# A change to a kernel

A Trainium2 kernel in raw Bass for eight cores. Each change is traced through the code before it is run; then its result is given, and at the end why.

## The inputs

From the reference program:

~~~python
kernel_name = 'mk_seq_postln_d1_jaxref_1024_c0ec82'
~~~

The reference program's inputs, by name, type and shape, before any split over the cores:

~~~text
L0_attn_resid: float32 [8, 4096, 1024]
L0_attn_W_Q: float32 [1024, 16, 64]
L0_attn_W_K: float32 [1024, 8, 64]
L0_attn_W_V: float32 [1024, 8, 64]
L0_attn_W_out: float32 [64, 16, 1024]
L0_attn_b_out: float32 [1024]
L0_ffn_wqkv: float32 [2, 1024, 1536]
L0_ffn_q_scale: float32 [2, 64]
L0_ffn_k_scale: float32 [2, 64]
L0_ffn_wo: float32 [2, 512, 1024]
L0_ffn_ln_g: float32 [2, 1024]
L0_ffn_ln_b: float32 [2, 1024]
L0_ffn_w1: float32 [2, 1024, 5460]
L0_ffn_b1: float32 [2, 5460]
L0_ffn_w2: float32 [2, 2730, 1024]
L0_ffn_b2: float32 [2, 1024]
~~~

## The kernel

This version passes the check below. Parts that the changes do not touch are left out, as marked.

~~~python
import numpy as np
import ml_dtypes
from contextlib import ExitStack
import concourse.bass as bass
import concourse.mybir as mybir
from concourse.bass_utils import run_bass_kernel_spmd
F32 = mybir.dt.float32
BF16 = mybir.dt.bfloat16
AF = mybir.ActivationFunctionType
ALU = mybir.AluOpType
T = 4096
D = 1024
NC = 8
QB = 512
NQB = T // QB
EPS = 1e-5
XW = 4160
XO = 64
# ... lines 19 to 32 left out
        return [(4 * b + 1, 128, 384, 128, 128), (4 * b + 3, 384, 128, 0, 0)]
    return [(4 * b + 2, 256, 256, 256, 256)]
def p1_first_col(b, s):
    return 256 if s == 4 * b + 2 else 0
def p1_plan():
    steps, start = [], []
    for b in range(NQB):
        start.append(len(steps))
# ... lines 41 to 75 stand in the diff
    sems = []
    def sem(n):
        sems.append(nc.alloc_semaphore(name="p1_" + n))
        return sems[-1]
    wq_s = en(nc.sbuf_tensor("a_wq", [128, NC, D], BF16))
    wk_s = en(nc.sbuf_tensor("a_wk", [128, NC, 512], BF16))
    wv_s = en(nc.sbuf_tensor("a_wv", [128, NC, 512], BF16))
    wo_s = en(nc.sbuf_tensor("a_wo", [128, NC, D], BF16))
    bo_s = en(nc.sbuf_tensor("a_bo", [128, D], F32))
    kt = en(nc.sbuf_tensor("a_kt", [128, 4, T], BF16))
    vt = en(nc.sbuf_tensor("a_vt", [128, T // 128, 4, 192], BF16))
    qt = en(nc.sbuf_tensor("a_qt", [128, 8, 512], BF16))
# ... lines 88 to 98 stand in the diff
    ps_s = [en(nc.psum_tensor(f"a_pss{i}", [128, 2, 512], F32)) for i in range(2)]
    ps_z = [en(nc.psum_tensor(f"a_psz{i}", [128, 512], F32)) for i in range(2)]
    ps_f = [en(nc.psum_tensor(f"a_psf{i}", [128, 512], F32)) for i in range(2)]
    w_in = [sem(f"w_in{i}") for i in range(4)]
    bo_in = sem("bo_in")
    x_in = [sem(f"x_in{i}") for i in range(2)]
    xr_in = [sem(f"xr_in{i}") for i in range(4)]
    x1_out = [sem(f"x1_out{i}") for i in range(4)]
    xt_out = sem("xt_out")
# ... lines 108 to 112 left out
    z_copied = sem("z_copied")
    den_ln = sem("den_ln")
    den_inv = sem("den_inv")
    zt_done = sem("zt_done")
    f_done = sem("f_done")
    f_free = sem("f_free")
    y_var = sem("y_var")
    y_ln = sem("y_ln")
    y_rstd = sem("y_rstd")
# ... lines 122 to 130 stand in the diff
    for g, (b, p, s) in enumerate(steps):
# ... lines 132 to 137 stand in the diff
    for it in units:
# ... lines 139 to 152 stand in the diff
        @blk.gpsimd
        def _(g):
            def load_x(tile):
                if tile >= 2:
                    g.wait_ge(f_done, unit_done("AT", (tile - 2) // 4, (tile - 2) % 4))
                g.dma_start(xin[:, tile % 2, :], dr["resid"][tile * 128:(tile + 1) * 128, :]
                            ).then_inc(x_in[tile % 2], 16)
            def add_bias(b, i):
# ... lines 161 to 164 left out
            g.dma_start(wk_s[:, :, :], dr["wk"]).then_inc(w_in[0], 16)
# ... lines 166 to 168 left out
            g.dma_start(wv_s[:, :, :], dr["wv"]).then_inc(w_in[1], 16)
            for c in range(0, NC, 2):
                g.dma_start(wq_s[:, c:c + 2, :], dr["wq"][:, c:c + 2, :]).then_inc(w_in[2], 16)
            load_x(4)
            load_x(5)
            for c in range(0, NC, 2):
                g.dma_start(wo_s[:, c:c + 2, :], dr["wo"][:, c:c + 2, :]).then_inc(w_in[3], 16)
            g.wait_ge(bo_in, 16)
            for b in range(NQB + 1):
                if b >= 1:
                    for i in range(4):
                        add_bias(b - 1, i)
                for tile in range(4 * b + 6, min(4 * b + 10, 4 * NQB)):
                    load_x(tile)
        @blk.sync
        def _(sy):
            sy.dma_start(bo_s[:, :], dr["bout"]).then_inc(bo_in, 16)
# ... lines 186 to 210 stand in the diff
        @blk.tensor
        def _(t):
# ... lines 213 to 222 stand in the diff
                    for c in range(NC):
                        inst = t.transpose(out[:, :].bitcast(BF16)[:, c * 128:(c + 1) * 128],
                                           xin[:, tile % 2, c * 128:(c + 1) * 128],
                                           ident_bf[:, :])
                elif kind == "CT":
# ... lines 228 to 261 stand in the diff
                    t.wait_ge(e_done, g - 1)
                if s == 0:
                    t.wait_ge(f_free, unit_done("Q", b, p))
                    if p == 0:
                        t.wait_ge(f_free, unit_done("K", b, 3))
                parts = p1_step_parts(b, s)
                masked = [q for q in parts if q[4] is not None]
                for n, (k, q0, w, c0, _m) in enumerate(parts):
                    for h in range(2):
                        inst = t.matmul(ps_s[g % 2][:, h, c0:c0 + w],
# ... lines 272 to 274 left out
                for n, (_k, _q, _w, _c, m) in enumerate(masked):
                    for h in range(2):
                        inst = t.matmul(ps_s[g % 2][:, h, m:m + 128], ident_bf[:, :], mk[:, :],
                                        start=False, stop=(n == len(masked) - 1),
                                        skip_group_check=True)
                inst.then_inc(s_done, 1)
            def values(g):
                b, p, s = steps[g]
                pi = 8 * b + p
                t.wait_ge(e_done, g + 1)
                if s == 0:
# ... lines 286 to 292 stand in the diff
                        inst = t.matmul(ps_z[h][:, q0:q0 + w],
                                        vt[:, k, p // 2, h * 64:h * 64 + 128],
                                        pt[:, g % 4, h, c0:c0 + w],
                                        start=(s == 0 and n == 0),
                                        stop=(s == n_st(b) - 1), skip_group_check=True)
                inst.then_inc(pv_done, 1)
            for u in first_units:
                unit(*u)
# ... lines 301 to 318 stand in the diff
                s.wait_ge(y_var, n + 1)
                s.activation(mv[:, i, 2:3], mv[:, i, 2:3], AF.Ln).then_inc(y_ln, 1)
                s.wait_ge(y_ln, n + 1)
                s.activation(mv[:, i, 3:4], mv[:, i, 2:3], AF.Exp, scale=-0.5
                             ).then_inc(y_rstd, 1)
            for it in range(last_it + 4):
                if it < NG:
                    b, p, si = steps[it]
# ... lines 327 to 332 left out
                for pi in range(8 * NQB):
                    if pair_last[pi] + 3 == it:
                        den(pi)
                for (b, i), at in w_tile_it.items():
                    if at + 1 == it:
                        rstd(b, i)
        @blk.vector
        def _(v):
            own = Count(v_own)
            def unit_out(kind, b, i):
                n = unit_no[kind, b, i]
                src = ps_f[n % 2]
                v.wait_ge(f_done, n + 1)
                if kind == "AT":
                    if i == 0 and b >= 1:
                        v.wait_ge(f_done, unit_done("Q", b - 1, 7))
                    v.tensor_copy(xT[:, :, i * 128:(i + 1) * 128],
                                  src[:, :].bitcast(BF16).rearrange("p (c j) -> p c j", c=NC)
                                  ).then_inc(f_free, 1)
                elif kind == "CT":
                    half = 2 * b + i // 2
                    if i % 2 == 0 and half >= 1:
                        v.wait_ge(xt_out, 16 * half)
                    v.tensor_copy(xs[:, :, (i % 2) * 128:(i % 2) * 128 + 128],
                                  src[:, :].bitcast(BF16).rearrange("p (c j) -> p c j", c=NC)
                                  ).then_inc(f_free, 1)
                elif kind == "K":
                    v.tensor_copy(kt[:, i, b * 512:(b + 1) * 512], src[:, :]).then_inc(f_free, 1)
                elif kind == "V":
# ... lines 362 to 365 left out
                    ).then_inc(f_free, 1)
                elif kind == "Q":
                    if b >= 1:
                        v.wait_ge(s_done, pair_last[8 * (b - 1) + i] + 1)
                    v.tensor_copy(qt[:, i, :], src[:, :]).then_inc(f_free, 1)
                else:
                    tile, h = i // 2, i % 2
                    v.wait_ge(res_set, 4 * b + tile + 1)
                    v.tensor_tensor(y[:, tile, h * 512:(h + 1) * 512], src[:, :],
                                    y[:, tile, h * 512:(h + 1) * 512], ALU.add
                                    ).then_inc(f_free, 1)
                    v.wait_ge(f_free, n + 1)
                    v.bn_stats(st[:, tile, h * 6:h * 6 + 6], y[:, tile, h * 512:(h + 1) * 512]
                               ).then_inc(v_own, 1)
                    own.val += 1
                    if h == 1:
                        v.wait_ge(v_own, own.val)
                        v.bn_aggr(mv[:, tile, 0:2], st[:, tile, :]).then_inc(v_own, 1)
                        own.val += 1
                        v.wait_ge(v_own, own.val)
# ... lines 386 to 419 stand in the diff
                for pi in range(8 * NQB):
                    if pair_last[pi] + 2 == it:
                        z_copy(pi)
                for (b, i), at in w_tile_it.items():
                    if at + 3 == it:
                        normalize(b, i)
    ctx.close()
# ... lines 427 to 442 left out
def p2_plan():
    steps, start = [], []
    for tb in range(NQB):
        start.append(len(steps))
        for p in range(4):
            for s in range(5 if tb else 3):
                steps.append((tb, p, s))
    start.append(len(steps))
    units = {}
    def new_block(tb):
        return ([("QK", tb, m) for m in range(8)] + [("V", tb, i) for i in range(4)]
                + [("SS", tb, 0)] + [("IB", tb, m) for m in (0, 4, 1, 5, 2, 6, 3, 7)])
    for tb in range(NQB):
        qk = [("QK", tb + 1, m) for m in range(8)] if tb + 1 < NQB else []
        rest = new_block(tb + 1)[8:] if tb + 1 < NQB else []
        wo = [("W", tb - 1, i) for i in range(8)] if tb else []
        if rest and wo:
            order = (qk + [rest[0], wo[0], rest[1], wo[1], rest[4], rest[2], wo[2], rest[3], wo[3]]
                     + [rest[5], wo[4], rest[6], wo[5], rest[7], wo[6], rest[8], wo[7]] + rest[9:])
        elif rest:
            order = qk + rest[:2] + [rest[4]] + rest[2:4] + rest[5:]
        else:
            order = wo
        weight = {"QK": 8, "V": 8, "SS": 8, "IB": 1, "W": 4}
        total = sum(weight[u[0]] for u in order)
        first = 5 if not rest else 0
        n, run = start[tb + 1] - start[tb] - first, 0
        for u in order:
            units.setdefault(start[tb] + first + (run * n) // total, []).append(u)
            run += weight[u[0]]
    for i in range(8):
        units.setdefault(start[NQB] + 5 + i // 2, []).append(("W", NQB - 1, i))
    return steps, start, units, new_block(0)
def p2_inner_attention(nc, dr, layer, x_in_d, xT_d, x_out_d, ident_bf, mk_i):
    ctx = ExitStack()
    en = ctx.enter_context
    L = str(layer)
    sems = []
    def sem(n):
        sems.append(nc.alloc_semaphore(name=f"p2{L}_{n}"))
        return sems[-1]
    sb = lambda n, shape, dt: en(nc.sbuf_tensor(f"b{L}_{n}", shape, dt))
# ... lines 485 to 489 left out
    xs = sb("xs", [128, 2, NC, 512], BF16)
# ... lines 491 to 501 left out
    zc = sb("zc", [128, 2, 512], F32)
    rd = sb("rd", [128, 512], F32)
    zt = sb("zt", [128, 2, 4, 512], BF16)
    xr = sb("xr", [128, 4, D], F32)
    ps_s = [en(nc.psum_tensor(f"b{L}_pss{i}", [128, 2, 512], F32)) for i in range(2)]
    ps_z = [en(nc.psum_tensor(f"b{L}_psz{i}", [128, 512], F32)) for i in range(2)]
# ... lines 508 to 522 left out
    f_done = sem("f_done")
# ... lines 524 to 532 left out
    z_copied = sem("z_copied")
    den_ln = sem("den_ln")
    den_inv = sem("den_inv")
    zt_done = sem("zt_done")
    steps, start, units, first_units = p2_plan()
    NG = len(steps)
    last_it = max(max(units), NG + 4)
    n_st = lambda tb: 5 if tb else 3
    pair_last = [start[tb] + (p + 1) * n_st(tb) - 1 for tb in range(NQB) for p in range(4)]
    pv_at = {}
    for g, (tb, p, s) in enumerate(steps):
        pv_at.setdefault(g + 2, []).append(g)
    order = first_units + [u for it in sorted(units) for u in units[it]]
    unit_no = {u: i for i, u in enumerate(order)}
    qk_count = {u: i + 1 for i, u in enumerate(u for u in order if u[0] == "QK")}
    out_count = {u: i + 1 for i, u in enumerate(u for u in order if u[0] != "QK")}
    def out_of(kind, tb, i):
        return out_count[kind, tb, i]
    def unit_done(kind, tb, i):
        return unit_no[kind, tb, i] + 1
    with nc.Block() as blk:
        @blk.gpsimd
        def _(g):
            def fold(tb):
                g.wait_ge(tab_in[tb % 2], 16 * (tb // 2 + 1))
                for i in range(4):
                    g.tensor_scalar(tabs[:, tb % 2, i, :], tabs[:, tb % 2, i, :], sc[:, i:i + 1],
                                    None, ALU.mult).then_inc(tab_set, 1)
            def rotate(tb, m):
# ... lines 562 to 565 left out
                g.tensor_tensor(sh[:, n % 2, :], sh[:, n % 2, :], tabs[:, tb % 2, side + 1, :],
                                ALU.mult).then_inc(sh_sin, 1)
# ... lines 568 to 581 left out
            for tb in range(NQB):
# ... lines 583 to 586 left out
        def _(sy):
            def load_x(tb):
                if tb >= 2:
                    sy.wait_ge(f_done, max(unit_done("V", tb - 2, 3), unit_done("QK", tb - 2, 7)))
                c0 = XO + tb * 512
                sy.dma_start(xs[:, tb % 2, 0:4, :],
                             xT_d[0:512, c0:c0 + 512].rearrange("(c p) j -> p c j", p=128)
                             ).then_inc(x_in[tb % 2], 16)
                sy.dma_start(xs[:, tb % 2, 4:8, :],
                             xT_d[512:1024, c0 - 1:c0 + 511]
# ... lines 597 to 602 left out
            def load_res(tb, i):
                t0 = 1 + (4 * tb + i) * 128
                if tb >= 1:
                    sy.wait_ge(x_out[i], 16 * tb)
                sy.dma_start(xr[:, i, :], x_in_d[t0:t0 + 128, :]).then_inc(xr_in[i], 16)
# ... lines 608 to 616 left out
            for tb in range(NQB):
                if tb >= 1:
                    for i in range(4):
                        t0 = 1 + (4 * (tb - 1) + i) * 128
                        sy.wait_ge(f_out, out_of("W", tb - 1, 2 * i + 1))
                        sy.dma_start(x_out_d[t0:t0 + 128, :], xr[:, i, :]).then_inc(x_out[i], 16)
                if tb + 2 < NQB:
# ... lines 624 to 628 left out
            for i in range(4):
                t0 = 1 + (4 * (NQB - 1) + i) * 128
                sy.wait_ge(f_out, out_of("W", NQB - 1, 2 * i + 1))
                sy.dma_start(x_out_d[t0:t0 + 128, :], xr[:, i, :]).then_inc(x_out[i], 16)
            for i in range(4):
                sy.wait_ge(x_out[i], 16 * NQB)
        @blk.tensor
        def _(t):
            def unit(kind, tb, i):
                n = unit_no[kind, tb, i]
                out = ps_f[n % 2]
                if n >= 2:
                    before = order[n - 2]
                    if before[0] == "QK":
                        t.wait_ge(qf_set, qk_count[before])
                    else:
                        t.wait_ge(f_out, out_count[before])
                if kind in ("QK", "V"):
                    t.wait_ge(x_in[tb % 2], 32 * (tb // 2 + 1))
                if kind == "QK":
                    t.wait_ge(wq_in, 64)
                    for c in range(NC):
                        inst = t.matmul(out[:, :], w_s[:, c, i * 128:(i + 1) * 128],
                                        xs[:, tb % 2, c, :], start=(c == 0), stop=(c == NC - 1))
                elif kind == "V":
                    t.wait_ge(wv_in, 32)
                    for c in range(NC):
                        inst = t.matmul(out[:, :], xs[:, tb % 2, c, i * 128:(i + 1) * 128],
                                        w_s[:, c, 1024:1536], start=(c == 0), stop=(c == NC - 1))
                elif kind == "SS":
                    t.wait_ge(con_in, 48)
                    for m in range(8):
                        t.wait_ge(sq_set, 8 * tb + m + 1)
                        inst = t.matmul(out[:, :], sel[:, m, :], sq[:, m, :],
                                        start=(m == 0), stop=(m == 7))
                elif kind == "IB":
                    t.wait_ge(inv_zero, 1)
                    t.wait_ge(inv_set, tb + 1)
                    inst = t.matmul(out[:, :], selb[:, i, :], inv[:, :], start=True, stop=True)
                else:
                    t.wait_ge(wo_in, 32)
                    t.wait_ge(zt_done, 8 * (tb + 1))
                    tile, h = i // 2, i % 2
                    for c in range(4):
                        inst = t.matmul(out[:, :], zt[:, tb % 2, c, tile * 128:(tile + 1) * 128],
                                        wo_s[:, c, h * 512:(h + 1) * 512],
                                        start=(c == 0), stop=(c == 3))
                inst.then_inc(f_done, 1)
            def key_tile(tb, k):
                return (tb * 4 + k - 4) % 12
            def scores(g):
                tb, p, s = steps[g]
# ... lines 681 to 684 left out
                parts = p2_step_parts(tb, s)
                for n, (k, q0, w, _m, _a) in enumerate(parts):
                    slot, c0 = key_tile(tb, k), p2_column(tb, s, n, q0)
                    for h in range(2):
                        t.matmul(ps_s[g % 2][:, h, c0:c0 + w],
# ... lines 690 to 693 left out
                for n, (_k, q0, _w, m, a) in enumerate(parts):
                    for h in range(2):
                        inst = t.matmul(ps_s[g % 2][:, h, m:m + 128], ident_bf[:, :], mk_i[:, a, :],
                                        start=False, stop=(n == len(parts) - 1),
                                        skip_group_check=True)
                inst.then_inc(s_done, 1)
            def values(g):
                tb, p, s = steps[g]
                pi = 4 * tb + p
                t.wait_ge(e_done, g + 1)
                if s == 0:
                    t.wait_ge(ones_set, 1)
                    t.wait_ge(f_out, out_of("V", tb, 3))
                    if pi >= 1:
                        t.wait_ge(z_copied, 2 * pi)
                for n, (k, q0, w, _m, _a) in enumerate(p2_step_parts(tb, s)):
                    c0 = p2_column(tb, s, n, q0)
                    for h in range(2):
                        inst = t.matmul(ps_z[h][:, q0:q0 + w],
                                        vt[:, key_tile(tb, k), p, h * 64:h * 64 + 128],
                                        pt[:, g % 4, h, c0:c0 + w], start=(s == 0 and n == 0),
                                        stop=(s == n_st(tb) - 1), skip_group_check=True)
                inst.then_inc(pv_done, 1)
            for u in first_units:
                unit(*u)
            for it in range(last_it + 1):
                if it < NG:
                    scores(it)
                for u in units.get(it, []):
                    unit(*u)
                for g in pv_at.get(it, []):
                    values(g)
        @blk.scalar
        def _(s):
            def take_qk(tb, m):
                n = 8 * tb + m
                u = ("QK", tb, m)
                s.wait_ge(f_done, unit_no[u] + 1)
# ... lines 732 to 738 left out
                if tb >= 1:
                    s.wait_ge(f_done, unit_done("SS", tb - 1, 0))
                s.activation(sq[:, m, :], qf[:, n % 4, :], AF.Square).then_inc(sq_set, 1)
            def norm(tb):
                s.wait_ge(f_out, out_of("SS", tb, 0))
                s.activation(ssr[:, :], ssr[:, :], AF.Ln).then_inc(ss_ln, 1)
                s.wait_ge(ss_ln, tb + 1)
                s.wait_ge(inv_zero, 1)
                if tb >= 1:
                    s.wait_ge(f_done, unit_done("IB", tb - 1, 7))
                s.activation(inv[0:16, :], ssr[:, :], AF.Exp, scale=-0.5).then_inc(inv_set, 1)
            def den(pi):
                s.wait_ge(z_copied, 2 * (pi + 1))
                if pi >= 1:
                    s.wait_ge(zt_done, 2 * pi)
                s.activation(rd[0:64, :], zc[64:128, 0, :], AF.Ln).then_inc(den_ln, 1)
                s.activation(rd[64:128, :], zc[0:64, 1, :], AF.Ln).then_inc(den_ln, 1)
                s.wait_ge(den_ln, 2 * (pi + 1))
                s.activation(rd[:, :], rd[:, :], AF.Exp, scale=-1.0).then_inc(den_inv, 1)
            for kind, tb, i in first_units:
                if kind == "QK":
                    take_qk(tb, i)
                elif kind == "SS":
                    norm(tb)
            for it in range(last_it + 4):
                if it < NG:
                    tb, p, si = steps[it]
# ... lines 766 to 771 left out
                for kind, tb, i in units.get(it - 1, []):
# ... lines 773 to 781 left out
        def _(v):
            def unit_out(kind, tb, i):
                n = unit_no[kind, tb, i]
                src = ps_f[n % 2]
                if kind == "QK":
# ... lines 787 to 791 left out
                    v.tensor_tensor(t1[:, i, :], qf[:, k % 4, :], tabs[:, tb % 2, 2 * (i // 4), :],
                                    ALU.mult).then_inc(t1_set, 1)
# ... lines 794 to 798 left out
                v.wait_ge(f_done, n + 1)
# ... lines 800 to 812 left out
                elif kind == "IB":
# ... lines 814 to 817 left out
                    v.tensor_tensor(dest, src[:, :], t1[:, i, :], ALU.mult).then_inc(f_out, 1)
# ... lines 819 to 824 left out
            def z_copy(pi):
                v.wait_ge(pv_done, pair_last[pi] + 1)
                if pi >= 1:
                    v.wait_ge(zt_done, 2 * pi)
                for h in range(2):
                    v.tensor_copy(zc[:, h, :], ps_z[h][:, :]).then_inc(z_copied, 1)
            def z_scale(pi):
                tb, p = pi // 4, pi % 4
                v.wait_ge(den_inv, pi + 1)
                if tb >= 2:
                    v.wait_ge(f_done, unit_done("W", tb - 2, 7))
                v.tensor_tensor(zt[0:64, tb % 2, p, :], zc[0:64, 0, :], rd[0:64, :], ALU.mult
                                ).then_inc(zt_done, 1)
                v.tensor_tensor(zt[64:128, tb % 2, p, :], zc[64:128, 1, :], rd[64:128, :], ALU.mult
                                ).then_inc(zt_done, 1)
# ... lines 840 to 857 left out
NW = 12
# ... lines 859 to 870 left out
def p3_inner_ffn(nc, dr, layer, x_in_d, x_out_d, xT_out_d, x1_d, out_d, ident_bf):
    ctx = ExitStack()
    en = ctx.enter_context
    L = str(layer)
    final = out_d is not None
    sems = []
    def sem(n):
        sems.append(nc.alloc_semaphore(name=f"p3{L}_{n}"))
        return sems[-1]
    sb = lambda n, shape, dt: en(nc.sbuf_tensor(f"c{L}_{n}", shape, dt))
# ... lines 881 to 897 left out
    else:
        yb = sb("yb", [128, 2, D], BF16)
        xs = sb("xs", [128, 2, NC, 128], BF16)
    ps = [en(nc.psum_tensor(f"c{L}_ps{i}", [128, 512], F32)) for i in range(6)]
    ps_t = [en(nc.psum_tensor(f"c{L}_pst{i}", [128, 512], F32)) for i in range(2)]
# ... lines 903 to 919 left out
    if final:
# ... lines 921 to 926 left out
        y_norm = sem("y_norm")
    else:
        yb_set = sem("yb_set")
        xt_out = [sem(f"xt_out{i}") for i in range(2)]
# ... lines 931 to 945 left out
    def unit_done(*u):
        return unit_no[u] + 1
    with nc.Block() as blk:
        @blk.gpsimd
        def _(g):
            def load_w1(n):
                q, j, a = n // (2 * NJ), (n % (2 * NJ)) // 2, n % 2
                if n >= NW:
                    old = n - NW
                    g.wait_ge(m_done, unit_done("ga"[old % 2], old // (2 * NJ),
# ... lines 956 to 987 left out
        def _(sy):
# ... lines 989 to 996 left out
            def load_y(n):
                if n >= NY:
                    sy.wait_ge(y_out[n % NY], 16 * (n // NY))
                if n >= NY and not final:
                    sy.wait_ge(yb_set, n - NY + 1)
# ... lines 1002 to 1008 left out
            def store_y(n):
                if final:
                    sy.wait_ge(y_norm, n + 1)
# ... lines 1012 to 1017 left out
            def store_xT(n):
                sy.wait_ge(tr_out, tr_no["x", n // NT, n % NT] + 1)
                sy.dma_start(xT_out_d[:, XO + n * 128:XO + (n + 1) * 128]
                             .rearrange("(c p) j -> p c j", p=128), xs[:, n % 2, :, :]
                             ).then_inc(xt_out[n % 2], 16)
# ... lines 1023 to 1031 left out
            for q in range(NB):
# ... lines 1033 to 1035 left out
                for i in range(NT):
# ... lines 1037 to 1041 left out
                    if not final and i >= 2:
                        store_xT(n - 2)
                    store_y(n)
                if not final:
                    store_xT(q * NT + NT - 2)
                    store_xT(q * NT + NT - 1)
            for i in range(NY):
                sy.wait_ge(y_out[i], 16 * (NB * NT // NY))
            if not final:
                for i in range(2):
                    sy.wait_ge(xt_out[i], 16 * (NB * NT // 2))
        @blk.tensor
        def _(t):
# ... lines 1055 to 1061 left out
            def up(kind, q, j, h):
# ... lines 1063 to 1067 left out
                for c in range(NC):
                    inst = t.matmul(ps[n % 6][:, :], w1_s[:, w % NW, c, :],
                                    hn[:, c, h * 512:(h + 1) * 512],
                                    start=(c == 0), stop=(c == NC - 1))
                inst.then_inc(m_done, 1)
            def down(q, i, h):
# ... lines 1074 to 1076 left out
                for j in range(NJ):
                    if i == 0 and h == 0:
                        t.wait_ge(m_out, out_count["a", q, j, 1])
                    inst = t.matmul(ps[n % 6][:, :], h2[:, j, i * 128:(i + 1) * 128],
                                    w2_s[:, j, h * 512:(h + 1) * 512],
                                    start=(j == 0), stop=(j == NJ - 1))
                inst.then_inc(m_done, 1)
            def turn(kind, q, i):
                n = tr_no[kind, q, i]
                src = hb if kind == "h" else yb
                if kind == "h":
                    t.wait_ge(hb_set, q * NT + i + 1)
                else:
                    t.wait_ge(yb_set, q * NT + i + 1)
                if n >= 2:
                    t.wait_ge(tr_out, n - 1)
                for c in range(NC):
                    inst = t.transpose(ps_t[n % 2][:, :].bitcast(BF16)[:, c * 128:(c + 1) * 128],
                                       src[:, i % 2, c * 128:(c + 1) * 128], ident_bf[:, :])
                inst.then_inc(tr_done, 1)
# ... lines 1097 to 1113 left out
        def _(s):
            def rstd(n):
                s.wait_ge(h_var, n + 1)
                s.activation(hmv[:, n % 2, 2:3], hmv[:, n % 2, 2:3], AF.Ln).then_inc(h_ln, 1)
# ... lines 1118 to 1120 left out
            def turned(kind, q, i):
# ... lines 1122 to 1124 left out
                if kind == "h":
                    s.wait_ge(con_in, 48)
                    if q >= 1:
                        s.wait_ge(m_done, unit_done("a", q - 1, NJ - 1, 1))
                    for c in range(NC):
                        inst = s.activation(hn[:, c, i * 128:(i + 1) * 128],
                                            src[:, c * 128:(c + 1) * 128], AF.Identity,
                                            scale=gb[:, 0, c:c + 1], bias=gb[:, 1, c:c + 1])
                else:
                    m = q * NT + i
                    if m >= 2:
                        s.wait_ge(xt_out[m % 2], 16 * (m // 2))
                    inst = s.activation(xs[:, m % 2, :, :],
                                        src.rearrange("p (c j) -> p c j", c=NC), AF.Identity)
                inst.then_inc(tr_out, 1)
# ... lines 1140 to 1147 left out
            def out_rstd(n):
                s.wait_ge(y_var, n + 1)
                s.activation(ymv[:, n % 2, 2:3], ymv[:, n % 2, 2:3], AF.Ln).then_inc(y_ln, 1)
# ... lines 1151 to 1174 left out
        def _(v):
# ... lines 1176 to 1191 left out
            def h_norm(n):
# ... lines 1193 to 1195 left out
                v.tensor_scalar(hb[:, n % 2, :], h_s[:, n % NH, :], hmv[:, n % 2, 0:1],
                                hmv[:, n % 2, 3:4], ALU.subtract, ALU.mult).then_inc(hb_set, 1)
            def gate(q, j, h):
# ... lines 1199 to 1201 left out
                if q >= 1 and j == 0:
                    v.wait_ge(m_done, unit_done("y", q - 1, NT - 1, 1))
                v.scalar_tensor_tensor(h2[:, j, h * 512:(h + 1) * 512], ps[unit_no[u] % 6][:, :],
                                       b1c[:, 0, j:j + 1], glu[:, (g_count["g", q, j, h] - 1) % 4, :],
                                       ALU.add, ALU.mult).then_inc(m_out, 1)
            def residual(q, i, h):
# ... lines 1208 to 1214 left out
                if final:
                    if n >= 2 and h == 0:
                        v.wait_ge(y_norm, n - 1)
# ... lines 1218 to 1227 left out
            def out_norm(n):
                v.wait_ge(y_rstd, n + 1)
                v.tensor_scalar(y[:, n % NY, :], y[:, n % NY, :], ymv[:, n % 2, 0:1],
                                ymv[:, n % 2, 3:4], ALU.subtract, ALU.mult).then_inc(y_norm, 1)
            def to_bf(n):
                if n >= 2:
                    v.wait_ge(tr_done, tr_no["x", (n - 2) // NT, (n - 2) % NT] + 1)
                v.tensor_copy(yb[:, n % 2, :], y[:, n % NY, :]).then_inc(yb_set, 1)
# ... lines 1236 to 1262 left out
def STAGE_IN():
    made = {"p1": ("x1", "xT1"), "p20": ("x2",), "p30": ("x3", "xT3"), "p21": ("x4",)}
    return {t: t.replace("T", "") for s, ts in made.items() if s not in STAGES for t in ts}
def build_program():
    nc = bass.Bass("TRN2", target_bir_lowering=False)
    def given(name, shape, dt=F32):
        return nc.dram_tensor(name, shape, dt, kind="ExternalInput").ap()
# ... lines 1270 to 1278 left out
        return nc.dram_tensor(name, shape, dt, kind=kind).ap()
    dr = {}
# ... lines 1281 to 1288 left out
    dr["x1"] = between("x1", [T + 1, D], F32, "p1", "p20", "p31")
    dr["xT1"] = between("xT1", [D, XW], BF16, "p1", "p20")
# ... lines 1291 to 1298 left out
    la = [dict(dr, wqkv=given(f"wqkv{l}", [128, NC, 1536]), wo_i=given(f"wo_i{l}", [128, 4, D]),
               sc=given(f"sc{l}", [128, 4]), w1=given(f"w1_{l}", [2 * NJ, 128, NC, 128]),
               w2=given(f"w2_{l}", [128, NJ, D]), b1=given(f"b1_{l}", [128, 2, NJ]),
               gb=given(f"gb{l}", [128, 2, NC]), b2=given(f"b2_{l}", [128, D]))
          for l in range(2)]
    out = between("out", [T, D], F32, "p31", "p61")
    with ExitStack() as ctx:
        en = ctx.enter_context
# ... lines 1307 to 1338 stand in the diff
            p1_outer_attention(nc, dr, ident_bf, mk_do)
        if "p20" in STAGES:
            p2_inner_attention(nc, la[0], 0, dr["x1"], dr["xT1"], dr["x2"], ident_bf, mk_i)
        if "p30" in STAGES:
            p3_inner_ffn(nc, la[0], 0, dr["x2"], dr["x3"], dr["xT3"], None, None, ident_bf)
        if "p21" in STAGES:
            p2_inner_attention(nc, la[1], 1, dr["x3"], dr["xT3"], dr["x4"], ident_bf, mk_i)
        if "p31" in STAGES:
            p3_inner_ffn(nc, la[1], 1, dr["x4"], None, None, dr["x1"], out, ident_bf)
# ... lines 1348 to 1420 left out
~~~

## The check

Each version is built for the chip and then run in the instruction-level simulator with its race detector on. The run must end, and the outputs must be finite and agree with the reference within bounds. A version can fail by a data race, a semaphore race, a deadlock, NaN or inf, wrong values, a read of memory that it has not written, or a refusal by the build. The simulator fills memory that was never written with NaN and refuses most reads of bytes that still belong to an earlier tile.

## Change 1, to the kernel above

~~~diff
--- before.py
+++ after.py
@@ -41,35 +41,45 @@
         for p in range(8):
             for s in range(4 * b + 3):
                 steps.append((b, p, s))
-    n_it = len(steps)
-    start.append(n_it)
-    units = {}
-    def put(it, unit):
-        units.setdefault(it, []).append(unit)
-    for b in range(NQB + 1):
-        i0 = start[b]
-        n = 4 * b + 3 if b < NQB else 4
-        if 1 <= b < NQB:
-            put(i0, ("Q", b, 7))
-        if b >= 1:
-            for i in range(8):
-                put(i0 + 6 + (i * max(n, 8)) // 8 if b < NQB else i0 + 6 + i // 2, ("W", b - 1, i))
-        if b + 1 < NQB:
-            for i in range(4):
-                put(i0 + n - 1 if b else i0, ("AT", b + 1, i))
-            rest = [("K", b + 1, i) for i in range(4)] + [("V", b + 1, i) for i in range(4)]
-            if b >= 1:
-                rest = rest[:2] + [("CT", b - 1, i) for i in range(4)] + rest[2:]
-            first = n if b else 1
-            span = 8 * n - first
-            for i, unit in enumerate(rest):
-                put(i0 + first + (i * span) // len(rest), unit)
-            for p in range(7):
-                put(i0 + (p + 1) * n, ("Q", b + 1, p))
-        elif b >= 1:
-            for i in range(4):
-                put(i0 + n + i * n if b < NQB else i0 + 14 + i, ("CT", b - 1, i))
-    return steps, start, units
+    start.append(len(steps))
+    parts = {}
+    def put(it, unit, c0=0, c1=NC):
+        parts.setdefault(it, []).append((unit, c0, c1))
+    def spread(its, group):
+        pieces = []
+        for u in group:
+            n = 1 if u[0] in ("AT", "CT") else NC
+            pieces += [(u, c) for c in range(n)]
+        for i, (u, c) in enumerate(pieces):
+            it = its[(i * len(its)) // len(pieces)]
+            if u[0] in ("AT", "CT"):
+                put(it, u)
+            elif it in parts and parts[it][-1][0] == u and parts[it][-1][2] == c:
+                parts[it][-1] = (u, parts[it][-1][1], c + 1)
+            else:
+                put(it, u, c, c + 1)
+    for b in range(NQB):
+        nxt, bef = b + 1 < NQB, b >= 1
+        n = 4 * b + 3
+        K = [("K", b + 1, i) for i in range(4)] if nxt else []
+        V = [("V", b + 1, i) for i in range(4)] if nxt else []
+        AT = [("AT", b + 1, i) for i in range(4)] if nxt else []
+        W = [("W", b - 1, i) for i in range(8)] if bef else []
+        CT = [("CT", b - 1, i) for i in range(4)] if bef else []
+        groups = [AT + K[0:2], W[0:2], W[2:4] + CT[0:1], W[4:6] + CT[1:2], W[6:8] + CT[2:3],
+                  K[2:4] + CT[3:4], V[0:2], V[2:4]]
+        for p in range(8):
+            i0 = start[b] + p * n + 2
+            if p == 0 and bef:
+                put(i0, ("Q", b, 7))
+            elif p >= 1 and nxt:
+                put(i0, ("Q", b + 1, p - 1))
+            spread(range(i0 + 1, i0 + n) if n > 3 else range(i0, i0 + n), groups[p])
+    for i in range(8):
+        put(start[NQB] + 6 + i // 2, ("W", NQB - 1, i))
+    for i in range(4):
+        put(start[NQB] + 14 + i, ("CT", NQB - 1, i))
+    return steps, start, parts
 def p1_outer_attention(nc, dr, ident_bf, mk):
     ctx = ExitStack()
     en = ctx.enter_context
@@ -88,11 +98,11 @@
     xT = en(nc.sbuf_tensor("a_xT", [128, NC, 512], BF16))
     xin = en(nc.sbuf_tensor("a_xin", [128, 2, D], BF16))
     pt = en(nc.sbuf_tensor("a_pt", [128, 4, 2, 512], BF16))
-    zc = en(nc.sbuf_tensor("a_zc", [128, 512], F32))
+    zc = en(nc.sbuf_tensor("a_zc", [128, 2, 512], F32))
     rd = en(nc.sbuf_tensor("a_rd", [128, 512], F32))
-    zt = en(nc.sbuf_tensor("a_zt", [128, 8, 512], BF16))
+    zt = en(nc.sbuf_tensor("a_zt", [128, 2, 8, 512], BF16))
     y = en(nc.sbuf_tensor("a_y", [128, 4, D], F32))
-    yb = en(nc.sbuf_tensor("a_yb", [128, 4, D], BF16))
+    yb = en(nc.sbuf_tensor("a_yb", [128, 2, D], BF16))
     xs = en(nc.sbuf_tensor("a_xs", [128, NC, 256], BF16))
     st = en(nc.sbuf_tensor("a_st", [128, 4, 12], F32))
     mv = en(nc.sbuf_tensor("a_mv", [128, 4, 4], F32))
@@ -122,9 +132,9 @@
     y_norm = sem("y_norm")
     yb_set = sem("yb_set")
     v_own = sem("v_own")
-    steps, start, units = p1_plan()
+    steps, start, parts = p1_plan()
     NG = len(steps)
-    last_it = max(max(units), NG + 4)
+    last_it = max(max(parts), NG + 4)
     n_st = lambda b: 4 * b + 3
     pair_last = [start[b] + (p + 1) * n_st(b) - 1 for b in range(NQB) for p in range(8)]
     pv_at = {}
@@ -132,6 +142,7 @@
         pv_at.setdefault(g + (3 if s == 0 else 2), []).append(g)
     first_units = ([("AT", 0, i) for i in range(4)] + [("K", 0, i) for i in range(4)]
                    + [("V", 0, i) for i in range(4)] + [("Q", 0, i) for i in range(8)])
+    units = {it: [u for u, _c0, c1 in parts[it] if c1 == NC] for it in sorted(parts)}
     order = first_units + [u for it in sorted(units) for u in units[it]]
     unit_no = {u: i for i, u in enumerate(order)}
     w_tile_it = {}
@@ -139,14 +150,6 @@
         for kind, b, i in units[it]:
             if kind == "W" and i % 2 == 1:
                 w_tile_it[b, i // 2] = it
-    z_scale_it = []
-    for pi in range(8 * NQB):
-        at = pair_last[pi] + 5
-        if pi % 8 == 0 and pi:
-            at = max(at, w_tile_it[pi // 8 - 1, 3] + 1)
-        if pi + 1 < 8 * NQB:
-            at = min(at, pair_last[pi + 1] + 2)
-        z_scale_it.append(at)
     def unit_done(kind, b, i):
         return unit_no[kind, b, i] + 1
     with nc.Block() as blk:
@@ -186,25 +189,29 @@
             for i in range(4):
                 sy.dma_start(y[:, i, :], dr["resid"][i * 128:(i + 1) * 128, :]
                              ).then_inc(xr_in[i], 16)
-            for b in range(1, NQB + 1):
+            def store_x1(b, i):
+                t0 = (4 * b + i) * 128
+                sy.wait_ge(y_norm, 4 * b + i + 1)
+                sy.dma_start(dr["x1"][1 + t0:1 + t0 + 128, :], y[:, i, :]).then_inc(x1_out[i], 16)
+            def store_xT(b, h):
+                t0 = b * 512 + h * 256
+                sy.wait_ge(f_free, unit_done("CT", b, 2 * h + 1))
+                sy.dma_start(dr["xT1"][:, XO + t0:XO + t0 + 256]
+                             .rearrange("(c p) j -> p c j", p=128), xs[:, :, :]
+                             ).then_inc(xt_out, 16)
+            for b in range(NQB):
+                for i in range(3):
+                    store_x1(b, i)
+                store_xT(b, 0)
+                store_x1(b, 3)
                 for i in range(4):
-                    t0 = (4 * (b - 1) + i) * 128
-                    sy.wait_ge(y_norm, 4 * (b - 1) + i + 1)
-                    sy.dma_start(dr["x1"][1 + t0:1 + t0 + 128, :], y[:, i, :]
-                                 ).then_inc(x1_out[i], 16)
-                for i in range(4):
-                    if b < NQB:
-                        t0 = (4 * b + i) * 128
-                        sy.wait_ge(x1_out[i], 16 * b)
-                        sy.wait_ge(yb_set, 4 * (b - 1) + i + 1)
+                    if b + 1 < NQB:
+                        t0 = (4 * (b + 1) + i) * 128
+                        sy.wait_ge(x1_out[i], 16 * (b + 1))
+                        sy.wait_ge(yb_set, 4 * b + i + 1)
                         sy.dma_start(y[:, i, :], dr["resid"][t0:t0 + 128, :]
                                      ).then_inc(xr_in[i], 16)
-                for h in range(2):
-                    t0 = (b - 1) * 512 + h * 256
-                    sy.wait_ge(f_free, unit_done("CT", b - 1, 2 * h + 1))
-                    sy.dma_start(dr["xT1"][:, XO + t0:XO + t0 + 256]
-                                 .rearrange("(c p) j -> p c j", p=128), xs[:, :, :]
-                                 ).then_inc(xt_out, 16)
+                store_xT(b, 1)
             for i in range(4):
                 sy.wait_ge(x1_out[i], 16 * NQB)
             sy.wait_ge(xt_out, 32 * NQB)
@@ -213,10 +220,11 @@
             def wait_bank(n):
                 if n >= 2:
                     t.wait_ge(f_free, n - 1)
-            def unit(kind, b, i):
+            def unit(kind, b, i, c0=0, c1=NC):
                 n = unit_no[kind, b, i]
                 out = ps_f[n % 2]
-                wait_bank(n)
+                if c0 == 0:
+                    wait_bank(n)
                 if kind == "AT":
                     tile = 4 * b + i
                     t.wait_ge(x_in[tile % 2], 16 * (tile // 2 + 1))
@@ -228,34 +236,39 @@
                     t.wait_ge(yb_set, 4 * b + i + 1)
                     for c in range(NC):
                         inst = t.transpose(out[:, :].bitcast(BF16)[:, c * 128:(c + 1) * 128],
-                                           yb[:, i, c * 128:(c + 1) * 128], ident_bf[:, :])
+                                           yb[:, i % 2, c * 128:(c + 1) * 128], ident_bf[:, :])
                 elif kind == "K":
-                    t.wait_ge(w_in[0], 16)
-                    t.wait_ge(f_free, unit_done("AT", b, 3))
-                    for c in range(NC):
+                    if c0 == 0:
+                        t.wait_ge(w_in[0], 16)
+                        t.wait_ge(f_free, unit_done("AT", b, 3))
+                    for c in range(c0, c1):
                         inst = t.matmul(out[:, :], wk_s[:, c, i * 128:(i + 1) * 128], xT[:, c, :],
                                         start=(c == 0), stop=(c == NC - 1))
                 elif kind == "V":
-                    t.wait_ge(w_in[1], 16)
-                    t.wait_ge(f_free, unit_done("AT", b, 3))
-                    for c in range(NC):
+                    if c0 == 0:
+                        t.wait_ge(w_in[1], 16)
+                        t.wait_ge(f_free, unit_done("AT", b, 3))
+                    for c in range(c0, c1):
                         inst = t.matmul(out[:, :], xT[:, c, i * 128:(i + 1) * 128], wv_s[:, c, :],
                                         start=(c == 0), stop=(c == NC - 1))
                 elif kind == "Q":
-                    t.wait_ge(w_in[2], 64)
-                    t.wait_ge(f_free, unit_done("AT", b, 3))
-                    for c in range(NC):
+                    if c0 == 0:
+                        t.wait_ge(w_in[2], 64)
+                        t.wait_ge(f_free, unit_done("AT", b, 3))
+                    for c in range(c0, c1):
                         inst = t.matmul(out[:, :], wq_s[:, c, i * 128:(i + 1) * 128], xT[:, c, :],
                                         start=(c == 0), stop=(c == NC - 1))
                 else:
-                    t.wait_ge(w_in[3], 64)
-                    t.wait_ge(zt_done, 8 * (b + 1))
+                    if c0 == 0:
+                        t.wait_ge(w_in[3], 64)
+                        t.wait_ge(zt_done, 16 * (b + 1))
                     tile, h = i // 2, i % 2
-                    for c in range(NC):
-                        inst = t.matmul(out[:, :], zt[:, c, tile * 128:(tile + 1) * 128],
+                    for c in range(c0, c1):
+                        inst = t.matmul(out[:, :], zt[:, b % 2, c, tile * 128:(tile + 1) * 128],
                                         wo_s[:, c, h * 512:(h + 1) * 512],
                                         start=(c == 0), stop=(c == NC - 1))
-                inst.then_inc(f_done, 1)
+                if c1 == NC:
+                    inst.then_inc(f_done, 1)
             def scores(g):
                 b, p, s = steps[g]
                 if g >= 2:
@@ -286,7 +299,7 @@
                     t.wait_ge(ones_set, 1)
                     t.wait_ge(f_free, unit_done("V", b, 3))
                     if pi >= 1:
-                        t.wait_ge(z_copied, 4 * pi)
+                        t.wait_ge(z_copied, 2 * pi)
                 parts = p1_step_parts(b, s)
                 for n, (k, q0, w, c0, _m) in enumerate(parts):
                     for h in range(2):
@@ -301,18 +314,19 @@
             for it in range(last_it + 1):
                 if it < NG:
                     scores(it)
-                for u in units.get(it, []):
-                    unit(*u)
+                for u, c0, c1 in parts.get(it, []):
+                    unit(*u, c0, c1)
                 for g in pv_at.get(it, []):
                     values(g)
         @blk.scalar
         def _(s):
             def den(pi):
-                s.wait_ge(z_copied, 4 * (pi + 1))
+                s.wait_ge(z_copied, 2 * (pi + 1))
                 if pi >= 1:
-                    s.wait_ge(zt_done, pi)
-                s.activation(rd[:, :], rd[:, :], AF.Ln).then_inc(den_ln, 1)
-                s.wait_ge(den_ln, pi + 1)
+                    s.wait_ge(zt_done, 2 * pi)
+                s.activation(rd[0:64, :], zc[64:128, 0, :], AF.Ln).then_inc(den_ln, 1)
+                s.activation(rd[64:128, :], zc[0:64, 1, :], AF.Ln).then_inc(den_ln, 1)
+                s.wait_ge(den_ln, 2 * (pi + 1))
                 s.activation(rd[:, :], rd[:, :], AF.Exp, scale=-1.0).then_inc(den_inv, 1)
             def rstd(b, i):
                 n = 4 * b + i
@@ -386,34 +400,34 @@
                         v.tensor_scalar(mv[:, tile, 2:3], mv[:, tile, 1:2], EPS, None, ALU.add
                                         ).then_inc(y_var, 1)
             def z_copy(pi):
-                b = pi // 8
                 v.wait_ge(pv_done, pair_last[pi] + 1)
                 if pi >= 1:
-                    v.wait_ge(zt_done, pi)
-                v.tensor_copy(zc[0:64, :], ps_z[0][0:64, :]).then_inc(z_copied, 1)
-                v.tensor_copy(rd[0:64, :], ps_z[0][64:128, :]).then_inc(z_copied, 1)
-                v.tensor_copy(rd[64:128, :], ps_z[1][0:64, :]).then_inc(z_copied, 1)
-                v.tensor_copy(zc[64:128, :], ps_z[1][64:128, :]).then_inc(z_copied, 1)
+                    v.wait_ge(zt_done, 2 * pi)
+                for h in range(2):
+                    v.tensor_copy(zc[:, h, :], ps_z[h][:, :]).then_inc(z_copied, 1)
             def z_scale(pi):
                 b, p = pi // 8, pi % 8
                 v.wait_ge(den_inv, pi + 1)
-                if p == 0 and b >= 1:
-                    v.wait_ge(f_done, unit_done("W", b - 1, 7))
-                v.tensor_tensor(zt[:, p, :], zc[:, :], rd[:, :], ALU.mult).then_inc(zt_done, 1)
+                if b >= 2:
+                    v.wait_ge(f_done, unit_done("W", b - 2, 7))
+                v.tensor_tensor(zt[0:64, b % 2, p, :], zc[0:64, 0, :], rd[0:64, :], ALU.mult
+                                ).then_inc(zt_done, 1)
+                v.tensor_tensor(zt[64:128, b % 2, p, :], zc[64:128, 1, :], rd[64:128, :], ALU.mult
+                                ).then_inc(zt_done, 1)
             def normalize(b, i):
                 n = 4 * b + i
                 v.wait_ge(y_rstd, n + 1)
                 v.tensor_scalar(y[:, i, :], y[:, i, :], mv[:, i, 0:1], mv[:, i, 3:4],
                                 ALU.subtract, ALU.mult).then_inc(y_norm, 1)
                 v.wait_ge(y_norm, n + 1)
-                if b >= 1:
-                    v.wait_ge(f_done, unit_done("CT", b - 1, i))
-                v.tensor_copy(yb[:, i, :], y[:, i, :]).then_inc(yb_set, 1)
+                if n >= 2:
+                    v.wait_ge(f_done, unit_done("CT", (n - 2) // 4, (n - 2) % 4))
+                v.tensor_copy(yb[:, i % 2, :], y[:, i, :]).then_inc(yb_set, 1)
             for u in first_units:
                 unit_out(*u)
             for it in range(last_it + 6):
                 for pi in range(8 * NQB):
-                    if z_scale_it[pi] == it:
+                    if min(pair_last[pi] + 5, (pair_last + [1 << 30])[pi + 1] + 2) == it:
                         z_scale(pi)
                 for u in units.get(it, []):
                     unit_out(*u)
@@ -1307,32 +1321,32 @@
         ident_bf = en(nc.sbuf_tensor("ident_bf", [128, 128], BF16))
         mk_do = en(nc.sbuf_tensor("mk_do", [128, 128], BF16))
         mk_i = en(nc.sbuf_tensor("mk_i", [128, 2, 128], BF16))
-        zrow = en(nc.sbuf_tensor("zrow", [1, D], F32))
-        zcol = en(nc.sbuf_tensor("zcol", [128, NC, XO], BF16))
+        zcol = en(nc.sbuf_tensor("zcol", [128, XO], BF16))
         boot = en(nc.semaphore("boot"))
         row_out = en(nc.semaphore("row_out"))
         zero_set = en(nc.semaphore("zero_set"))
         with nc.Block() as blk:
             @blk.vector
             def _(v):
-                v.memset(zrow[:, :], 0.0).then_inc(zero_set, 1)
-                v.memset(zcol[:, :, :], 0.0).then_inc(zero_set, 1)
+                v.memset(zcol[:, :], 0.0).then_inc(zero_set, 1)
             @blk.sync
             def _(sy):
                 sy.dma_start(ident_bf[:, :], dr["ident"]).then_inc(boot, 16)
                 sy.dma_start(mk_do[:, :], dr["mask_do"]).then_inc(boot, 16)
                 sy.dma_start(mk_i[:, :, :], dr["mask_i"]).then_inc(boot, 16)
-                sy.wait_ge(zero_set, 2)
+                sy.wait_ge(zero_set, 1)
                 n_out = 0
                 for x, made in ((dr["x2"], "p20"), (dr["x4"], "p21")):
                     if made in STAGES:
-                        sy.dma_start(x[0:1, :], zrow[:, :]).then_inc(row_out, 16)
+                        sy.dma_start(x[0:1, :].rearrange("a (p j) -> (a p) j", p=32),
+                                     zcol[0:32, :].bitcast(F32)).then_inc(row_out, 16)
                         n_out += 16
                 for xT, made in ((dr["xT1"], "p1"), (dr["xT3"], "p30")):
                     if made in STAGES:
-                        sy.dma_start(xT[:, 0:XO].rearrange("(c p) j -> p c j", p=128),
-                                     zcol[:, :, :]).then_inc(row_out, 16)
-                        n_out += 16
+                        for c in range(NC):
+                            sy.dma_start(xT[c * 128:(c + 1) * 128, 0:XO], zcol[:, :]
+                                         ).then_inc(row_out, 16)
+                            n_out += 16
                 sy.wait_ge(boot, 48)
                 sy.wait_ge(row_out, n_out)
         if "p1" in STAGES:
~~~

### Trace

1. Hunks in order.
 - `p1_plan` returns `parts`, a map from iteration to (unit, c0, c1), so K, V and W units may be split over iterations.
 - `zc` becomes [128,2,512], `zt` [128,2,8,512], `yb` [128,2,D].
 - `units`, `order` and `last_it` derive from `parts`; `z_scale_it` goes.
 - The sync queue is reordered into `store_x1` and `store_xT`.
 - Tensor: `unit` takes c0 and c1, waits at c0 == 0 and increments at c1 == NC. CT reads `yb[:, i % 2]`, W reads `zt[:, b % 2]` and waits on 16*(b+1).
 - `den`, `z_copy` and `z_scale` take new counts and halves; `normalize` waits on the CT two tiles back.
 - Boot: `zrow` goes, `zcol` becomes [128,64], and zero stores are split per chunk.

2. Plan order. Could a split unit be interleaved with another unit?
 - Block 0, n = 3: p = 0 uses iterations 2..4 for AT(1) then K(1,0..1); p = 1..4 hold only Q(1,p-1); p = 5 holds Q(1,4), then K2, K3 in 17..19.
 - Block 1, n = 7: `put(i0, ("Q", b, 7))` at start+2, the group in start+3..start+8, the next Q at start+9.
 - Each block ends at start[b+1]+1 at the latest, and the next begins at start[b+1]+2.
 - Pieces are appended in sequence, so start order equals completion order. Taking units with `c1 == NC` gives the numbering the tensor queue executes, and bank n % 2 never holds two open units.
 - `ps_s`, `ps_z` and `ps_f` fill 4 + 2 + 2 = 8 banks. Interleaved scores and values therefore use other banks, and their start flags clear only their own bank, as the Trainium skill's PSUM page says.

3. xT, qt, kt and vt under the new plan.
 - AT(b+1) follows Q(b,7) on the tensor queue, and the vector still waits `unit_done("Q", b - 1, 7)` (in AT's own index) before overwriting xT. K, V and the other Q units of the old block precede that Q.
 - Q(b+1,p-1) at start+p*n+2 overwrites `qt` slot p-1. The vector waits for s_done of pair p-1, whose last step is start+p*n-1, already issued.
 - V(b+1,3) ends at start[b+1]+1 at the latest, while `values(start[b+1])` runs at +3 and waits for its f_free. K(b+1,3) ends in pair 5, before the next block's scores. Both waits can be met.

4. W and CT timing, block 1 (offsets from start[1]). Does any CT need a `normalize` that the vector reaches only after that CT's drain?
 - W1 ends at 15, so tile 0 normalizes at 18; CT0 is at 22.
 - W3 ends at 22, tile 1 at 25; CT1 at 29. W5 ends at 29, tile 2 at 32; CT2 at 36. W7 ends at 36, tile 3 at 39; CT3 at 43.
 - The `yb` slot waits: tile 2 needs CT0 (22), tile 3 needs CT1 (29), and the next block's tiles 0 and 1 need CT2 and CT3. All lie earlier.
 - Block 7, n = 31, is different because group 5 holds CT3 alone. W7's last piece is 15*30//17 = 26, iteration i0+27, so tile 3 normalizes at i0+30. CT3 sits at the next i0+1 = i0+32, which is still later.

5. Tail. W(7,i) is at NG+6+i//2 and CT(7,i) at NG+14+i. Tile 2 normalizes at NG+11 and now waits for CT(7,0), planned at NG+14: is that a cycle?
 - CT(7,0) waits for the bank of W6, drained by the vector at NG+9, and for yb_set 29, set at NG+9. No scores remain, so the tensor queue reaches it without further vector work.
 - Tile 3 at NG+12 waits for CT(7,1), which needs W7 drained at NG+9 and yb_set 30 from NG+10.
 - CT(7,2) needs CT0's drain at vector iteration NG+14, which lies after both normalizations. The chain finishes; no cycle exists.

6. Sync queue. `store_xT(b, 0)` waits for CT(b,1), drained without CT2.
 - CT2's drain waits xt_out at 16*(2b+1). The queue needs y_norm for tiles 0..2 (tile 2 at 32 against CT2 at 36) and CT1, then issues that store.
 - `store_x1(b, 3)` needs tile 3, whose yb slot depends only on CT1. Reloads then wait x1_out 16*(b+1), exactly one store per tile per block, and yb_set 4b+i+1, after the cast has read y.
 - `store_xT(b, 1)` follows. CT(b+1,0) waits 16*(2b+2), so only one xs store is in flight and every wait takes a full multiple of 16. The final 32*NQB agrees.
 - The gpsimd loads of tiles 4b+6..4b+9 wait for AT units in pair 0, and `add_bias(b-1)` needs reloads finished after the previous block's pair 4. The `add_bias` body is left out and unchanged; nothing printed makes it wait on a later unit.

7. Denominator path.
 - `z_copy(pi)` increments z_copied twice; `den` waits 2*(pi+1), and the next values waits 2*pi.
 - `rd[0:64]` takes zc[64:128,0] and `rd[64:128]` takes zc[0:64,1], the same quarters the old copies moved. The Exp waits den_ln 2*(pi+1).
 - z_scale waits den_inv pi+1, so both Ln reads and both copies precede it. It adds two zt_done; the next z_copy and den wait 2*pi.
 - Both SBUF inputs of each multiply start at the same partition, 0 or 64, so the vector hazard of unequal start quadrants does not arise. The Ln runs on ScalarE with aligned halves, as `p2` also has it.

8. `zt` reuse. z_scale of block b writes slot b % 2 after `unit_done("W", b - 2, 7)`, executed in pair 4 of block b-1. W(b) waits 16*(b+1) = 8 pairs times 2.
 - z_scale time: for n = 3, pair_last+5 equals the next pair_last+2, and the loop runs z_scale before z_copy. The last pair uses NG+4, before W at NG+6, with den at NG+2.

9. SBUF space, near the limit, per partition.
 - KiB: wq 16, wk 8, wv 8, wo 16, bo 4, kt 32, vt 48, qt 8, xT 8, xin 4, pt 8, zc 4, rd 2, zt 16, y 16, yb 4, xs 4, total 206 = 210944 B.
 - Adding st 192, mv 64, ident 256, mk_do 256, mk_i 512 and zcol 128 gives 212352 B.
 - The Trainium skill's SBUF page gives about 208 KiB usable. That leaves about 500 B, so it fits. The smaller `zcol` and absent `zrow` save 4992 B; without that it would not fit.

10. Boot. `zcol[0:32, :].bitcast(F32)` is [32,32], and the row view is 32 by 32, 1024 floats. The memset is awaited by `zero_set` 1. With all stages, row_out reaches 2*16 + 16*16 = 288, which `n_out` counts. Only zeros are read, so the bitcast is harmless.

11. Split units: the first piece does the waits, later pieces read the same settled operands, and `start`/`stop` fall on c = 0 and 7. Whether the builder objects to a group open across matmuls on other banks is not shown; it would be a small risk.

12. Forecast: no fault found. The riskiest access is the two-slot `yb` write at the tail, closed by `v.wait_ge(f_done, unit_done("CT", (n - 2) // 4, (n - 2) % 4))`, which step 5 shows can always be met. The margin of about 500 B is the next risk. A pass is expected.

Verdict before the run: it passes the check (chance of passing: 87 in 100).

### Result

The version passed the check.

## Why change 1 passed

A near version deadlocked:

~~~text
DeadlockException: Deadlock detected!
simulate(): machine quiescent with 5 timeline(s) still parked — deadlock:
  Core 0: SP waits for DVE, DVE waits for SP.
  Core 0: SP is stuck at I-240 (EventSemaphore, just before kernel.py:196): p1_y_norm (Sem133) is 3 and must be >= 4. DVE I-14787 (TensorScalarPtr, kernel.py:416) would add 1, but comes 13 instructions after I-14774, where DVE is stuck; 28 more instructions would add to it.
  Core 0: DVE is stuck at I-14774 (EventSemaphore, just before kernel.py:366): p1_xt_out (Sem118) is 0 and must be >= 16. SP I-255 (DMACopy, kernel.py:208) would add 16, but comes 15 instructions after I-240, where SP is stuck; 15 more instructions would add to it.
[cut]
~~~

From that version to this one:

~~~diff
--- before.py
+++ after.py
@@ -190,23 +190,27 @@
                 sy.dma_start(y[:, i, :], dr["resid"][i * 128:(i + 1) * 128, :]
                              ).then_inc(xr_in[i], 16)
-            for b in range(1, NQB + 1):
+            def store_x1(b, i):
+                t0 = (4 * b + i) * 128
+                sy.wait_ge(y_norm, 4 * b + i + 1)
+                sy.dma_start(dr["x1"][1 + t0:1 + t0 + 128, :], y[:, i, :]).then_inc(x1_out[i], 16)
+            def store_xT(b, h):
+                t0 = b * 512 + h * 256
+                sy.wait_ge(f_free, unit_done("CT", b, 2 * h + 1))
+                sy.dma_start(dr["xT1"][:, XO + t0:XO + t0 + 256]
+                             .rearrange("(c p) j -> p c j", p=128), xs[:, :, :]
+                             ).then_inc(xt_out, 16)
+            for b in range(NQB):
+                for i in range(3):
+                    store_x1(b, i)
+                store_xT(b, 0)
+                store_x1(b, 3)
                 for i in range(4):
-                    t0 = (4 * (b - 1) + i) * 128
-                    sy.wait_ge(y_norm, 4 * (b - 1) + i + 1)
-                    sy.dma_start(dr["x1"][1 + t0:1 + t0 + 128, :], y[:, i, :]
-                                 ).then_inc(x1_out[i], 16)
-                for i in range(4):
-                    if b < NQB:
-                        t0 = (4 * b + i) * 128
-                        sy.wait_ge(x1_out[i], 16 * b)
-                        sy.wait_ge(yb_set, 4 * (b - 1) + i + 1)
+                    if b + 1 < NQB:
+                        t0 = (4 * (b + 1) + i) * 128
+                        sy.wait_ge(x1_out[i], 16 * (b + 1))
+                        sy.wait_ge(yb_set, 4 * b + i + 1)
                         sy.dma_start(y[:, i, :], dr["resid"][t0:t0 + 128, :]
                                      ).then_inc(xr_in[i], 16)
-                for h in range(2):
-                    t0 = (b - 1) * 512 + h * 256
-                    sy.wait_ge(f_free, unit_done("CT", b - 1, 2 * h + 1))
-                    sy.dma_start(dr["xT1"][:, XO + t0:XO + t0 + 256]
-                                 .rearrange("(c p) j -> p c j", p=128), xs[:, :, :]
-                                 ).then_inc(xt_out, 16)
+                store_xT(b, 1)
             for i in range(4):
                 sy.wait_ge(x1_out[i], 16 * NQB)
~~~

The order on the sync queue was the likeliest break. `xs` holds one pair of tiles, so in `unit_out` the vector queue stops before CT(b,2) at `v.wait_ge(xt_out, 16 * half)`, with half = 2b+1. In the new plan, for every block but the last, CT(b,2) drains before tile 3 of the block is normalized: CT(b,2) ends group 4, at most two iterations after W7's last piece, and `normalize` comes three after that piece.

The near version stored all four x1 tiles before any xT half. Its message shows SP waiting for `p1_y_norm` to reach 4 while it is 3, and DVE waiting for `p1_xt_out` to reach 16 while it is 0. DVE's missing increment lies 13 instructions past its stop, SP's 15 past its own: a cycle in block 0.

Here the queue runs `for i in range(3): store_x1(b, i)`, then `store_xT(b, 0)`, then `store_x1(b, 3)`. The first half needs only CT(b,1), so xt_out reaches 16, DVE passes CT(b,2) and later sets y_norm to 4. The rule comes from the code: each queue runs its waits in program order, and no increment may stand behind a wait that needs it.

On a chip. No chip run of this version is shown, and a pass in the simulator leaves that open.

The trace in hindsight. The forecast was right. Step 6 decided it: the queue needs "tiles 0..2" and CT1, then issues the store that CT(b,2) waits for.

Step 4's special case, "Block 7, n = 31", also holds on a recount. W[6:8] + CT[2:3] has 17 pieces over 30 iterations, W7's last piece at index 15 gives offset 26, so i0+27 and i0+30 hold; CT3, alone in group 5, falls on that group's first iteration, i0+31+1 = i0+32. Block 7 thus stands.

Step 11 left the builder's view of open groups as a doubt, and step 6 rested on the left-out `add_bias`; the pass settles both for the simulator.

To carry over. When units are rescheduled around a single staging buffer, recheck the order of the storing queue: each store that frees the buffer must precede any wait whose increment the blocked engine issues only after reusing it.
